# A change to a kernel

A Trainium2 kernel in raw Bass. Each change is traced through the code before it is run; then its result is given, and at the end why.

## The inputs

From the reference program:

~~~python
kernel_name = 'mk_adaln_ffn_d1_seqx_r4_5651e8'
_drawn_inputs = setup_inputs
def setup_inputs(seed: int=0):
    np.random.seed(seed)
    _w = jnp.asarray
    def _rec_inputs():
        import jax
        import jax.numpy as jnp
        _rk = jax.random.key(seed)
        x = 7.22e-05 + 1 * jax.random.normal(jax.random.fold_in(_rk, 1), (8, 512, 256), jnp.float32)
        _lenS = 512 - jax.random.randint(jax.random.fold_in(_rk, 7), (8,), 0, max(1, 512 // 4) + 1, jnp.int32)
        _lenS2 = 512 - jax.random.randint(jax.random.fold_in(_rk, 8), (8,), 0, max(1, 512 // 4) + 1, jnp.int32)
        cond_2048 = 0.997298 + 0.498944 * jax.random.normal(jax.random.fold_in(_rk, 11), (8, 512), jnp.float32)
        return (x, cond_2048)
    x, cond_2048 = _rec_inputs()
    def _L0_cond_setup():
        import jax, jax.numpy as jnp
        import numpy as np
        EPS_IN = 1e-05
        EPS_DM = 1e-08
        def _dcoef(weight, style):
            return jax.lax.rsqrt(jnp.einsum('oi,bi->bo', jnp.square(weight), jnp.square(style)) + EPS_DM)
        key = jax.random.key(seed)
        ks = jax.random.split(key, 7)
        B, S, H = (8, 256, 256)
        lim = 1.0 / np.sqrt(H)
        u = lambda k, shp: jax.random.uniform(k, shp, jnp.float32, -lim, lim)
        return {'x': jax.random.normal(ks[0], (B, S, H), jnp.float32), 'q_weight': u(ks[1], (H, H)), 'k_weight': u(ks[2], (H, H)), 'v_weight': u(ks[3], (H, H)), 'w_weight': u(ks[4], (H, H)), 'u_weight': u(ks[5], (H, H)), 'styles': jax.random.normal(ks[6], (B, 2 * H), jnp.float32) * 0.5 + 1.0, 'num_heads': 16}
    _L0_cond_all = _L0_cond_setup()
    _L0_cond_in = {k: v for k, v in _L0_cond_all.items() if k in ('q_weight', 'k_weight', 'v_weight', 'w_weight', 'u_weight')}
    del _L0_cond_all
    def _L0_ffn_setup():
        import jax, jax.numpy as jnp
        import numpy as np
        INT8_MAX = 127.0
        def _absmax_scale(x, axes):
            amax = jnp.max(jnp.abs(x), axis=axes, keepdims=True)
            return jnp.maximum(amax, 1e-12) / INT8_MAX
        key = jax.random.key(seed)
        k1, k2 = jax.random.split(key)
        lhs = jax.random.normal(k1, (4, 2048, 256), dtype=jnp.float32)
        rhs = jax.random.normal(k2, (256, 256), dtype=jnp.float32)
        return {'lhs': lhs, 'rhs': rhs}
    _L0_ffn_all = _L0_ffn_setup()
    _L0_ffn_in = {k: v for k, v in _L0_ffn_all.items() if k in ('rhs',)}
    del _L0_ffn_all
    return {'x': x, 'cond_2048': cond_2048, 'L0_cond_q_weight': _L0_cond_in['q_weight'], 'L0_cond_k_weight': _L0_cond_in['k_weight'], 'L0_cond_v_weight': _L0_cond_in['v_weight'], 'L0_cond_w_weight': _L0_cond_in['w_weight'], 'L0_cond_u_weight': _L0_cond_in['u_weight'], 'L0_ffn_rhs': _L0_ffn_in['rhs']}
def setup_inputs(seed=0):
    import zlib
    import numpy as np
    out = dict(_drawn_inputs(seed))
    spreads = {}
    factors = {}
    for name, (base, spread) in spreads.items():
        noise = np.random.default_rng([zlib.crc32(name.encode()), seed]).standard_normal(out[name].shape)
        drawn = base * np.exp(spread * noise) if base else spread * noise
        out[name] = jnp.asarray(drawn.astype(out[name].dtype))
    for name, factor in factors.items():
        out[name] = (out[name] * factor).astype(out[name].dtype)
    return out
~~~

## The kernel

This version passes the check below. Parts that the changes do not touch are left out, as marked.

~~~python
from contextlib import ExitStack
import concourse.bass as bass
from concourse import mybir
F32 = mybir.dt.float32
BF16 = mybir.dt.bfloat16
I32 = mybir.dt.int32
ALU = mybir.AluOpType
ACT = mybir.ActivationFunctionType
# ... lines 9 to 14 stand in the diff
Q_PARTS = (0, 0, 1, 1, 0, 2)
K_PARTS = (0, 1, 0, 1, 2, 0)
WQ, WK, WV, WW, WU = range(5)
class Tally:
    def __init__(self, sem):
        self.sem, self.base, self.count = sem, 0, 0
# ... lines 21 to 24 left out
        self.base, self.count = index * per_turn + self.start, 0
    def end_loop(self, turns):
        assert self.count == self.per_turn, (self.count, self.per_turn)
        self.base, self.count = self.start + turns * self.per_turn, 0
def adaln_ffn_kernel(nc, x, cond, wq, wk, wv, ww, wu, rhs, out):
    B, S, H = x.shape
    NH, D = 16, H // 16
    KT = S // P
    HC = H // P
    G = NH // 4
    HG = P // D
    NB = len(Q_PARTS)
    BIAS = NB * D
    ROWS = BIAS + 3
    DV = 32
# ... lines 40 to 43 left out
    NW = 3
    M_USES = NH * KT + 1
    STACK = 4 * NB * 16
    parts_dram = nc.dram_tensor("parts_dram", (4, P, 3, S), BF16).ap()
    shift_dram = nc.dram_tensor("shift_dram", (NH, 3, S), BF16).ap()
    rows_dram = nc.dram_tensor("rows_dram", (B, 3, H), F32).ap()
    ctx = ExitStack()
    with ctx:
        def sb(name, shape, dt=F32):
            return ctx.enter_context(nc.sbuf_tensor(name, shape, dt))
        def sem(name):
# ... lines 55 to 61 stand in the diff
        rhs_q = sb("rhs_q", [P, HC, H], BF16)
# ... lines 63 to 74 stand in the diff
        rows = sb("rows", [P, 4, H])
        xn = sb("xn", [P, KT, H])
        stats = sb("stats", [P, KT, 6])
        mv = sb("mv", [P, KT, 2])
        var_eps = sb("var_eps", [P, KT])
        rstd = sb("rstd", [P, KT])
        col_now = sb("col_now", [P, 4])
# ... lines 82 to 89 stand in the diff
        w_demod = sb("w_demod", [P, 2, HC, H])
        skip = sb("skip", [P, 2, HC, H])
        v_aug = sb("v_aug", [P, 2, KT, NH, DV])
        q_stack = sb("q_stack", [P, 2, NH, S], BF16)
        k_stack = sb("k_stack", [P, 2, NH, S], BF16)
        row_max = sb("row_max", [P, KT, NH])
        shift = sb("shift", [NH, 3, S], BF16)
        shift_rest = sb("shift_rest", [NH, S])
        probs = sb("probs", [P, 2, 4, S])
        o_t = sb("o_t", [P, G, S])
        setup = q_stack[:, 1, :, :].rearrange("p h t -> p (h t)").bitcast(F32)
# ... lines 101 to 106 stand in the diff
        o_nat = sb("o_nat", [P, KT, H])
        o_t2 = sb("o_t2", [P, HC, S])
# ... lines 109 to 144 stand in the diff
        assert len(FULL) == STEP_USES
        def uses(has_a, has_z):
# ... lines 147 to 152 left out
        def run_steps(eng, step, tally=None, per_turn=0):
# ... lines 154 to 163 left out
            step(B - 1, (B - 1) % 2, has_a=False, has_z=True, base=uses_before(B - 1), bank=uses_before(B - 1))
        LAST_Z = uses_before(B - 1) + Z_USES
# ... lines 166 to 178 stand in the diff
            def step(t, par, has_a, has_z, base, bank, prologue=False):
                a = 0 if prologue else t + 1
                pa = 0 if prologue else 1 - par
                if has_a:
                    if not prologue:
                        wait(v_ready, a * 2)
# ... lines 185 to 193 stand in the diff
                        wait(res_added, z)
                    sp.dma_start(x_res[:, :, :], x[z].rearrange("(k p) h -> p k h", p=P)).then_inc(res_loaded, 16)
                if has_a:
                    if not prologue and not (isinstance(t, int) and t == 0):
                        wait(exp_done, t * UNITS)
                    for n in range(4):
                        g, is_k = n // 2, n % 2
                        wait(low_ready, a * 4 + (n + 1))
                        if not prologue:
                            wait(stack_loaded, a * STACK + n * NB * 16)
                        sp.dma_start(parts_dram[n], parts[:, n, :, :]).then_inc(parts_written, 16)
                        wait(parts_written, a * 64 + 16 * (n + 1))
                        stack, which = (k_stack, K_PARTS) if is_k else (q_stack, Q_PARTS)
                        for j in range(NB):
# ... lines 208 to 218 stand in the diff
                if has_z:
                    store(t - 1)
            def store(z):
                wait(res_added, z + 1)
                sp.dma_start(out[z].rearrange("(k p) h -> p k h", p=P), res[:, :, :]).then_inc(out_stored, 16)
            run_steps(sp, step)
            wait(res_added, B - 1)
            sp.dma_start(x_res[:, :, :], x[B - 1].rearrange("(k p) h -> p k h", p=P)).then_inc(res_loaded, 16)
            store(B - 1)
            wait(out_stored, 16 * B)
        @block.gpsimd
# ... lines 230 to 272 stand in the diff
                    for c in range(HC):
                        last = nc.gpsimd.tensor_scalar(wv_scaled[:, c, :], wv_nat[:, c, :], col_now[:, 2 + c:3 + c],
                                                       None, ALU.mult)
# ... lines 276 to 288 stand in the diff
                                                ).then_inc(low_ready, 1)
                if has_z:
                    add_residual(t - 1)
            def add_residual(z):
                pool.wait_ge(res_ready, z + 1)
                pool.wait_ge(res_loaded, z * 16 + 16)
                nc.gpsimd.tensor_tensor(res[:, :, :], res[:, :, :], x_res[:, :, :], ALU.add).then_inc(res_added, 1)
            run_steps(pool, step)
            add_residual(B - 1)
# ... lines 298 to 303 stand in the diff
                if n % 2 == 0:
                    act.wait_ge(col_ready, a + 1)
# ... lines 306 to 313 left out
            def step(t, par, has_a, has_z, base, bank, prologue=False):
                at = uses(has_a, has_z)
# ... lines 316 to 319 left out
                for r in range(ROUNDS):
                    for u in (2 * r, 2 * r + 1):
# ... lines 322 to 324 left out
                        pair = 2 * (u % 2)
# ... lines 326 to 336 left out
        def _(dve):
            chain = Tally(dve_step)
            def link(instruction):
# ... lines 340 to 360 stand in the diff
            link(nc.vector.reciprocal(rhs_inv[:, :], rhs_scale[:, :]))
            for c in range(HC):
# ... lines 363 to 404 stand in the diff
                pa = 0 if prologue else 1 - par
                pz = 1 - par
                def ready(kind, n):
                    use = at[(kind, n)]
                    dve.wait_ge(work_ready, base + (use + 1))
                    return work[:, (bank + use) % NW, :]
                if has_z:
                    z_normalise(ready, pz)
                if has_a:
                    dve.wait_ge(xs_ready, a + 1)
# ... lines 415 to 429 left out
                if has_a:
                    for c in range(HC):
                        link(nc.vector.tensor_copy(x_t[:, pa, c, :], ready("xt", c)))
                        dve.sem_inc(work_freed, 1)
                        dve.sem_inc(xt_ready, 1)
                    if not prologue:
                        dve.wait_ge(low_ready, a * 4)
                    for n in range(4):
# ... lines 438 to 444 stand in the diff
                            dve.wait_ge(col_ready, a + 1)
                            link(nc.vector.scalar_tensor_tensor(rest[:, n, :], bank_qk, col_now[:, g:g + 1],
# ... lines 447 to 469 stand in the diff
                            ready("v", half_v).rearrange("p (k h d) -> p k h d", k=2, d=D),
                            rows[:, 1, :].rearrange("p (h d) -> p h d", d=D).unsqueeze(1).broadcast_to([P, 2, NH, D]),
                            ALU.mult).then_inc(v_ready, 1)
                        dve.wait_ge(v_ready, a * 2 + (half_v + 1))
                        dve.sem_inc(work_freed, 1)
# ... lines 475 to 477 left out
            def row_shift(a):
                dve.wait_ge(flag_ready, a + 1)
                dve.sem_inc(spare, 1)
                small = dve.value_load(flag[0:1, 0:1], min_val=0, max_val=1)
                with dve.If(small == 1):
                    dve.sem_inc(m_freed, M_USES)
                with dve.Else():
                    for k in range(KT):
                        for h in range(NH):
                            n = k * NH + h
# ... lines 488 to 494 stand in the diff
                    nc.vector.scalar_tensor_tensor(shift_rest[:, :], m_t, -1.0, shift[:, 0, :], ALU.mult, ALU.subtract)
                    dve.drain()
# ... lines 497 to 500 left out
                    dve.wait_ge(m_freed, a * M_USES + M_USES)
                    dve.sem_inc(spare, 1)
                dve.sem_inc(shift_ready, 1)
# ... lines 504 to 544 left out
            at = uses(False, True)
            def ready(kind, n):
                use = at[(kind, n)]
                dve.wait_ge(work_ready, LAST_Z + use + 1)
                return work[:, (LAST_Z + use) % NW, :]
# ... lines 550 to 553 left out
        def _(pe):
            def transpose(dst, src, rows=P):
                return nc.tensor.transpose(dst, src, ident[0:rows, 0:rows])
            def claim(n):
# ... lines 558 to 600 stand in the diff
                    last = transpose(bank[:, kc * H + c * P:kc * H + (c + 1) * P], rhs_t[:, c, kc * P:(kc + 1) * P])
            last.then_inc(work_ready, 1)
# ... lines 603 to 605 left out
            last.then_inc(work_ready, 1)
            def step(t, par, has_a, has_z, base, bank, prologue=False):
                at = uses(has_a, has_z)
                a = 0 if prologue else t + 1
                pa = 0 if prologue else 1 - par
                def claimed(kind, n):
                    use = at[(kind, n)]
                    pe.wait_ge(work_freed, base + (use - NW + 1))
                    return work[:, (bank + use) % NW, :]
# ... lines 615 to 656 left out
            def a_fills(a, pa, claimed, uses_done):
                def x_transposed():
                    pe.wait_ge(xn_ready, a + 1)
                    for c in range(HC):
# ... lines 661 to 663 left out
                        last.then_inc(work_ready, 1)
                def projected(kind, g):
                    if kind == "q" and g == 0:
                        pe.wait_ge(xt_ready, a * 2 + 2)
                    bank = claimed(kind, g)
                    m = WQ if kind == "q" else WK
                    for c in range(HC):
# ... lines 671 to 703 stand in the diff
                small = pe.value_load(flag[0:1, 0:1], min_val=0, max_val=1)
                with pe.If(small == 1):
                    pe.sem_inc(m_ready, M_USES)
                with pe.Else():
                    pe.wait_ge(work_freed, uses_done)
                    pe.wait_ge(stack_loaded, a * STACK + STACK)
                    for k in range(KT):
                        for h in range(NH):
                            n = k * NH + h
                            if n >= NW:
                                pe.wait_ge(m_freed, a * M_USES + (n - NW + 1))
# ... lines 715 to 722 left out
            def z_fills(z, pz, claimed):
# ... lines 724 to 737 left out
                def projected(i):
                    if i == 0:
                        pe.wait_ge(ot_ready, z * HC + HC)
                        pe.wait_ge(skip_ready, z + 1)
                        pe.wait_ge(wd_ready, z + 1)
                    bank = claimed("y", i)
                    for k in range(2):
                        tok = slice((2 * i + k) * P, (2 * i + k + 1) * P)
                        operands = [(x_t[:, pz, c, tok], skip[:, pz, c, :]) for c in range(HC)]
                        operands += [(o_t2[:, c, tok], w_demod[:, pz, c, :]) for c in range(HC)]
                        for n, (lhs, right) in enumerate(operands):
                            last = nc.tensor.matmul(bank[:, k * H:(k + 1) * H], lhs, right, start=(n == 0),
                                                    stop=(n == len(operands) - 1))
                    last.then_inc(work_ready, 1)
                def quantised_transposed():
# ... lines 753 to 758 left out
                def int_product(q):
                    if q == 0:
                        pe.wait_ge(yqt_ready, z * HC + HC)
                    bank = claimed("ffn", q)
                    for c in range(HC):
                        last = nc.tensor.matmul(bank[:, 0:H], y_qt[:, c, q * P:(q + 1) * P], rhs_q[:, c, :],
                                                start=(c == 0), stop=(c == HC - 1))
                    last.then_inc(work_ready, 1)
                def pair(f, i, j):
                    def both():
                        f(i)
# ... lines 770 to 784 stand in the diff
    import numpy as _np
# ... lines 786 to 799 left out
~~~

## The check

Each version is built for the chip and then run in the instruction-level simulator with its race detector on. The run must end, and the outputs must be finite and agree with the reference within bounds. A version can fail by a data race, a semaphore race, a deadlock, NaN or inf, wrong values, a read of memory that it has not written, or a refusal by the build. The simulator fills memory that was never written with NaN and refuses most reads of bytes that still belong to an earlier tile. The race detector takes semaphore waits and drains, with what follows from them, as order. Queue order serves between TensorE's matmuls and transposes, except in the row-tile case below; on another engine it does not order a compute instruction's write after an earlier compute instruction's read, whatever the distance. It also counts as data races, when nothing orders them, two engines on one PSUM bank and 32-partition quadrant, reads included; two matmuls from different row tiles of one tiling mode into one bank and quadrant; and two Pool instructions in which different Q7 cores both read or both write the same 16 partitions, the cores being counted from each operand's start partition. A wait on an engine's compute instruction covers its earlier compute instructions. Most reads of SBUF or PSUM bytes last written under another tensor's name are refused, padding included.

## Change 1, to the kernel above

~~~diff
--- before.py
+++ after.py
@@ -9,6 +9,7 @@
 AX = mybir.AxisListType
 P = 128
 INT8_MAX = 127.0
+BF16_ONES = 0x803F80 / 2.0 ** 23
 MAGIC = 1.5 * 2.0 ** 23
 EPS_NORM, EPS_DEMOD, EPS_AMAX = 1e-5, 1e-8, 1e-12
 SAFE_SCORE = 60.0
@@ -55,7 +56,9 @@
             return ctx.enter_context(nc.semaphore(name))
         ident = sb("ident", [P, P])
         ones = sb("ones", [P, P])
-        head_ones = sb("head_ones", [P, HG])
+        head_ones = sb("head_ones", [P, 32])
+        head_ones_b = sb("head_ones_b", [P, 32], BF16)
+        no_shift = sb("no_shift", [NH, 3 * S // 2])
         half = sb("half", [P, 1])
         wv_nat = sb("wv_nat", [P, HC, H])
         w_t = sb("w_t", [P, 5, HC, H])
@@ -63,12 +66,13 @@
         rhs_amax = sb("rhs_amax", [P, HC])
         rhs_scale = sb("rhs_scale", [P, HC])
         rhs_inv = sb("rhs_inv", [P, HC])
-        rhs_diag = sb("rhs_diag", [P, HC, P])
         rhs_scale_row = sb("rhs_scale_row", [P, H])
         cond_nat = sb("cond_nat", [B, 2 * H])
         cond_t = sb("cond_t", [P, 2 * HC, B])
         cond_sq = sb("cond_sq", [P, 2 * HC, B])
-        demod = sb("demod", [P, 3 * HC, B])
+        demod = sb("demod", [P, 5 * HC, B])
+        demod_sum = sb("demod_sum", [P, 5 * HC, B])
+        demod_t = sb("demod_t", [P, 5 * HC, B])
         cols = sb("cols", [P, B, 4])
         demod_rows = sb("demod_rows", [B, 3, H])
         x_sb = sb("x_sb", [P, KT, H])
@@ -82,8 +86,10 @@
         x_t = sb("x_t", [P, 2, HC, S])
         parts = sb("parts", [P, 4, 3, S], BF16)
         rest = sb("rest", [P, 4, S])
-        qk_max = sb("qk_max", [P, 4])
-        qk_prod = sb("qk_prod", [P, 2, HC])
+        squares = sb("squares", [P, 4, S], BF16)
+        norm_max = sb("norm_max", [P, 1])
+        norm_row = sb("norm_row", [1, P])
+        norm_prod = sb("norm_prod", [1, 2, HG])
         bound = sb("bound", [1, 1])
         flag = sb("flag", [1, 1], I32)
         wv_scaled = sb("wv_scaled", [P, HC, H])
@@ -101,6 +107,7 @@
         w_nat = setup[:, 0:5 * HC * H].rearrange("p (m c i) -> p m c i", m=5, c=HC)
         rhs_nat = setup[:, 5 * HC * H:6 * HC * H].rearrange("p (c o) -> p c o", c=HC)
         rhs_t = setup[:, 6 * HC * H:7 * HC * H].rearrange("p (c o) -> p c o", c=HC)
+        rhs_diag = setup[:, 7 * HC * H:7 * HC * H + HC * P].rearrange("p (c o) -> p c o", c=HC)
         w_sq = probs[:, :, :, :].rearrange("p r j t -> p (r j t)")[:, 0:5 * HC * H].rearrange(
             "p (m c i) -> p m c i", m=5, c=HC)
         inv_den = sb("inv_den", [P, KT, NH])
@@ -109,36 +116,38 @@
         amax = sb("amax", [P, KT])
         y_scale = sb("y_scale", [P, KT])
         y_inv = sb("y_inv", [P, KT])
-        y_q = sb("y_q", [P, KT, H])
+        y_q = o_nat
         y_qt = sb("y_qt", [P, HC, S], BF16)
         res = sb("res", [P, KT, H])
         x_res = sb("x_res", [P, KT, H])
         scores = ctx.enter_context(nc.psum_tensor("scores", [P, 4, S], F32))
         o_acc = ctx.enter_context(nc.psum_tensor("o_acc", [P, S], F32))
         work = ctx.enter_context(nc.psum_tensor("work", [P, NW, S], F32))
-        w_loaded, rhs_loaded, cond_loaded = sem("w_loaded"), sem("rhs_loaded"), sem("cond_loaded")
-        rows_stored, rows_loaded = sem("rows_stored"), sem("rows_loaded")
+        w_loaded = [sem(f"w_loaded{m}") for m in range(5)]
+        rhs_loaded, wv_loaded, cond_loaded = sem("rhs_loaded"), sem("wv_loaded"), sem("cond_loaded")
+        rows_stored, rows_loaded, style_loaded = sem("rows_stored"), sem("rows_loaded"), sem("style_loaded")
         x_loaded, res_loaded, out_stored = sem("x_loaded"), sem("res_loaded"), sem("out_stored")
         parts_written, stack_loaded = sem("parts_written"), sem("stack_loaded")
         shift_written, shift_loaded = sem("shift_written"), sem("shift_loaded")
         pool_setup, const_ready = sem("pool_setup"), sem("const_ready")
-        demod_summed, demod_ready = sem("demod_summed"), sem("demod_ready")
+        demod_summed, root_ready, demod_ready = sem("demod_summed"), sem("root_ready"), sem("demod_ready")
+        wt_ready, w_sq_ready, rhs_ready, ones_ready = sem("wt_ready"), sem("w_sq_ready"), sem("rhs_ready"), sem("ones_ready")
         cols_ready, demod_rows_ready = sem("cols_ready"), sem("demod_rows_ready")
         work_ready, work_freed = sem("work_ready"), sem("work_freed")
-        w_sq_ready = sem("w_sq_ready")
         col_ready, xs_ready, wvs_ready, wd_ready = sem("col_ready"), sem("xs_ready"), sem("wvs_ready"), sem("wd_ready")
         var_ready, rstd_ready, xn_ready, xt_ready = sem("var_ready"), sem("rstd_ready"), sem("xn_ready"), sem("xt_ready")
         hi_ready, mid_ready, low_ready = sem("hi_ready"), sem("mid_ready"), sem("low_ready")
-        prod_ready, flag_ready, skip_ready, v_ready = sem("prod_ready"), sem("flag_ready"), sem("skip_ready"), sem("v_ready")
+        squares_ready, norms_summed, norms_ready = sem("squares_ready"), sem("norms_summed"), sem("norms_ready")
+        flag_ready, skip_ready, v_ready = sem("flag_ready"), sem("skip_ready"), sem("v_ready")
         m_ready, m_freed = sem("m_ready"), sem("m_freed")
-        shift_zeroed, shift_ready = sem("shift_zeroed"), sem("shift_ready")
+        shift_ready = sem("shift_ready")
         st_ready, exp_done, pv_done, o_saved = sem("st_ready"), sem("exp_done"), sem("pv_done"), sem("o_saved")
         on_ready, ot_ready, yq_ready, yqt_ready = sem("on_ready"), sem("ot_ready"), sem("yq_ready"), sem("yqt_ready")
         res_ready, res_added = sem("res_ready"), sem("res_added")
         dve_step = sem("dve_step")
         spare = sem("spare")
         FULL = ([("on", q) for q in range(KT)] + [("ot", c) for c in range(HC)] + [("y", 0), ("y", 1)]
-                + [("xt", c) for c in range(HC)] + [("q", 0), ("k", 0), ("q", 1), ("k", 1), ("skip", 0), ("bound", 0),
+                + [("xt", c) for c in range(HC)] + [("q", 0), ("k", 0), ("q", 1), ("k", 1), ("bound", 0), ("skip", 0),
                                                     ("v", 0), ("v", 1)]
                 + [("yqt", c) for c in range(HC)] + [("ffn", q) for q in range(KT)])
         A_KINDS = ("xt", "q", "k", "skip", "bound", "v")
@@ -166,13 +175,19 @@
         block = ctx.enter_context(nc.Block())
         @block.sync
         def _(sp):
-            for m, w in enumerate((wq, wk, wv, ww, wu)):
-                sp.dma_start(w_nat[:, m, :, :], w.rearrange("(c p) i -> p c i", p=P)).then_inc(w_loaded, 16)
-            sp.dma_start(wv_nat[:, :, :], wv.rearrange("(c p) i -> p c i", p=P)).then_inc(rhs_loaded, 16)
-            sp.dma_start(rhs_nat[:, :, :], rhs.rearrange("(c p) o -> p c o", p=P)).then_inc(rhs_loaded, 16)
+            def load_x(a):
+                sp.dma_start(x_sb[:, :, :], x[a].rearrange("(k p) h -> p k h", p=P)).then_inc(x_loaded, 16)
+                sp.dma_start(rows[:, 0, :], cond[a, 0:H].partition_broadcast(P)).then_inc(style_loaded, 16)
+            def load_rows(a):
+                sp.dma_start(rows[:, 1:4, :], rows_dram[a].partition_broadcast(P)).then_inc(rows_loaded, 16)
+            for m, w in ((WQ, wq), (WV, wv), (WU, wu)):
+                sp.dma_start(w_nat[:, m, :, :], w.rearrange("(c p) i -> p c i", p=P)).then_inc(w_loaded[m], 16)
+            load_x(0)
+            sp.dma_start(wv_nat[:, :, :], wv.rearrange("(c p) i -> p c i", p=P)).then_inc(wv_loaded, 16)
             sp.wait_ge(demod_rows_ready, 1)
             sp.dma_start(rows_dram[:, :, :], demod_rows[:, :, :]).then_inc(rows_stored, 16)
             sp.wait_ge(rows_stored, 16)
+            load_rows(0)
             def wait(semaphore, value):
                 sp.wait_ge(semaphore, value)
                 sp.sem_inc(spare, 1)
@@ -185,9 +200,8 @@
                         wait(wd_ready, a)
                         wait(xs_ready, a)
                         wait(skip_ready, a)
-                    sp.dma_start(x_sb[:, :, :], x[a].rearrange("(k p) h -> p k h", p=P)).then_inc(x_loaded, 16)
-                    sp.dma_start(rows[:, 0, :], cond[a, 0:H].partition_broadcast(P)).then_inc(rows_loaded, 16)
-                    sp.dma_start(rows[:, 1:4, :], rows_dram[a].partition_broadcast(P)).then_inc(rows_loaded, 16)
+                        load_x(a)
+                        load_rows(a)
                 if has_z:
                     z = t - 1
                     if not (isinstance(t, int) and t == 1):
@@ -208,11 +222,13 @@
                             sp.dma_start(stack[j * D:(j + 1) * D, pa, g * HG:(g + 1) * HG, :],
                                          parts_dram[n, :, which[j], :].rearrange("(h d) t -> d h t", d=D)
                                          ).then_inc(stack_loaded, 16)
-                    wait(shift_zeroed, a + 1)
-                    wait(shift_ready, a + 1)
-                    if not prologue:
-                        wait(shift_loaded, a * 16)
-                    sp.dma_start(shift_dram[:, :, :], shift[:, :, :]).then_inc(shift_written, 16)
+                    wait(flag_ready, a + 1)
+                    small = sp.value_load(flag[0:1, 0:1], min_val=0, max_val=1)
+                    with sp.If(small == 1):
+                        sp.dma_start(shift_dram[:, :, :], no_shift[:, :].bitcast(BF16)).then_inc(shift_written, 16)
+                    with sp.Else():
+                        wait(shift_ready, a + 1)
+                        sp.dma_start(shift_dram[:, :, :], shift[:, :, :]).then_inc(shift_written, 16)
                     wait(shift_written, a * 16 + 16)
                     sp.dma_start(q_stack[BIAS:ROWS, pa, :, :], shift_dram.rearrange("h j t -> j h t")
                                  ).then_inc(shift_loaded, 16)
@@ -230,43 +246,46 @@
         def _(pool):
             nc.gpsimd.memset(ident[:, :], 0.0).then_inc(pool_setup, 1)
             nc.gpsimd.memset(head_ones[:, :], 1.0).then_inc(pool_setup, 1)
-            nc.gpsimd.memset(half[:, :], -0.5).then_inc(pool_setup, 1)
-            pool.wait_ge(pool_setup, 3)
+            pool.wait_ge(pool_setup, 2)
             nc.gpsimd.affine_select(out=ident[:, :], in_=ident[:, :], compare_op=ALU.not_equal, fill=1.0, base=0,
                                     pattern=[[-1, P]], channel_multiplier=1).then_inc(const_ready, 1)
             nc.gpsimd.affine_select(out=head_ones[:, :], in_=head_ones[:, :], compare_op=ALU.is_ge, fill=0.0, base=0,
-                                    pattern=[[-D, HG]], channel_multiplier=1).then_inc(pool_setup, 1)
+                                    pattern=[[-D, 32]], channel_multiplier=1).then_inc(pool_setup, 1)
+            pool.wait_ge(pool_setup, 3)
+            nc.gpsimd.affine_select(out=head_ones[:, :], in_=head_ones[:, :], compare_op=ALU.is_ge, fill=0.0,
+                                    base=D - 1, pattern=[[D, 32]], channel_multiplier=-1).then_inc(pool_setup, 1)
             pool.wait_ge(pool_setup, 4)
-            nc.gpsimd.affine_select(out=head_ones[:, :], in_=head_ones[:, :], compare_op=ALU.is_ge, fill=0.0,
-                                    base=D - 1, pattern=[[D, HG]], channel_multiplier=-1).then_inc(const_ready, 1)
-            pool.wait_ge(demod_summed, 1)
-            nc.gpsimd.tensor_tensor(demod[:, :, :], demod[:, :, :],
-                                    half[:, :].unsqueeze(2).broadcast_to([P, 3 * HC, B]), ALU.pow
-                                    ).then_inc(demod_ready, 1)
-            pool.wait_ge(demod_summed, 3)
-            nc.gpsimd.tensor_tensor(demod_rows[:, :, :], demod_rows[:, :, :],
-                                    half[0:B, :].unsqueeze(2).broadcast_to([B, 3, H]), ALU.pow
-                                    ).then_inc(demod_ready, 1)
+            nc.gpsimd.tensor_copy(head_ones_b[:, :], head_ones[:, :]).then_inc(const_ready, 1)
+            nc.gpsimd.memset(half[:, :], -0.5).then_inc(pool_setup, 1)
+            nc.gpsimd.memset(ones[:, :], 1.0).then_inc(const_ready, 1)
+            nc.gpsimd.memset(no_shift[:, :], 0.0).then_inc(ones_ready, 1)
+            nc.gpsimd.memset(v_aug[:, :, :, :, :], 1.0).then_inc(ones_ready, 1)
+            pool.wait_ge(pool_setup, 5)
             def step(t, par, has_a, has_z, base, bank, prologue=False):
                 a = 0 if prologue else t + 1
                 pa = 0 if prologue else 1 - par
                 if has_a:
+                    pool.wait_ge(x_loaded, a * 16 + 16)
+                    pool.wait_ge(style_loaded, a * 16 + 16)
+                    if not prologue:
+                        pool.wait_ge(xt_ready, a * 2)
+                    for k in range(KT):
+                        last = nc.gpsimd.tensor_tensor(xn[:, k, :], x_sb[:, k, :], rows[:, 0, :], ALU.mult)
+                    last.then_inc(xs_ready, 1)
+                    if prologue:
+                        pool.wait_ge(xs_ready, 1)
+                        nc.gpsimd.memset(k_stack[BIAS:ROWS, :, :, :].rearrange("p b h t -> p (b h t)").bitcast(F32),
+                                         BF16_ONES).then_inc(ones_ready, 1)
+                        pool.wait_ge(ones_ready, 3)
+                    pool.wait_ge(var_ready, a + 1)
+                    nc.gpsimd.tensor_tensor(rstd[:, :], var_eps[:, :], half[:, :].broadcast_to([P, KT]), ALU.pow).then_inc(rstd_ready, 1)
                     pool.wait_ge(cols_ready, 1)
                     if not prologue:
                         pool.wait_ge(flag_ready, a)
                         pool.wait_ge(low_ready, a * 4)
                     nc.gpsimd.tensor_copy(col_now[:, :], cols[:, a, :]).then_inc(col_ready, 1)
-                    pool.wait_ge(x_loaded, a * 16 + 16)
-                    pool.wait_ge(rows_loaded, a * 32 + 32)
-                    if not prologue:
-                        pool.wait_ge(xt_ready, a * 2)
-                    for k in range(KT):
-                        last = nc.gpsimd.tensor_tensor(xn[:, k, :], x_sb[:, k, :], rows[:, 0, :], ALU.mult)
-                    last.then_inc(xs_ready, 1)
-                    pool.wait_ge(var_ready, a + 1)
-                    nc.gpsimd.tensor_tensor(rstd[:, :], var_eps[:, :], half[:, :].broadcast_to([P, KT]), ALU.pow).then_inc(rstd_ready, 1)
                     pool.wait_ge(col_ready, a + 1)
-                    pool.wait_ge(rhs_loaded, 32)
+                    pool.wait_ge(wv_loaded, 16)
                     if not prologue:
                         pool.wait_ge(skip_ready, a)
                     pool.sem_inc(spare, 1)
@@ -276,13 +295,10 @@
                     last.then_inc(wvs_ready, 1)
                     if has_z:
                         pool.wait_ge(work_ready, base + 8)
+                    pool.wait_ge(rows_loaded, a * 16 + 16)
                     for c in range(HC):
                         last = nc.gpsimd.tensor_tensor(w_demod[:, pa, c, :], w_t[:, WW, c, :], rows[:, 2, :], ALU.mult)
                     last.then_inc(wd_ready, 1)
-                    if not prologue:
-                        pool.wait_ge(shift_written, a * 16)
-                        pool.sem_inc(spare, 1)
-                    nc.gpsimd.memset(shift[:, :, :], 0.0).then_inc(shift_zeroed, 1)
                     for n in range(4):
                         pool.wait_ge(mid_ready, a * 4 + (n + 1))
                         nc.gpsimd.tensor_tensor(parts[:, n, 2, :], rest[:, n, :], parts[:, n, 1, :], ALU.subtract
@@ -298,6 +314,14 @@
         @block.scalar
         def _(act):
             act.dma_start(cond_nat[:, :], cond[:, :]).then_inc(cond_loaded, 16)
+            for m, w in ((WK, wk), (WW, ww)):
+                act.dma_start(w_nat[:, m, :, :], w.rearrange("(c p) i -> p c i", p=P)).then_inc(w_loaded[m], 16)
+            act.dma_start(rhs_nat[:, :, :], rhs.rearrange("(c p) o -> p c o", p=P)).then_inc(rhs_loaded, 16)
+            for m in range(5):
+                act.wait_ge(wt_ready, m + 1)
+                nc.scalar.activation(w_sq[:, m, :, :], w_t[:, m, :, :], ACT.Square).then_inc(w_sq_ready, 1)
+            act.wait_ge(demod_summed, 1)
+            nc.scalar.activation(demod[:, :, :], demod_sum[:, :, :], ACT.Sqrt).then_inc(root_ready, 1)
             def high_part(a, n, base, bank, at, prologue):
                 use = at[("k" if n % 2 else "q", n // 2)]
                 act.wait_ge(work_ready, base + (use + 1))
@@ -340,21 +364,49 @@
                 instruction.then_inc(dve_step, 1)
                 chain.count += 1
                 dve.wait_ge(dve_step, chain.value())
-            link(nc.vector.memset(ones[:, :], 1.0))
-            link(nc.vector.memset(v_aug[:, :, :, :, :], 1.0))
-            link(nc.vector.memset(k_stack[BIAS:ROWS, :, :, :], 1.0))
             def use_wait(n):
                 dve.wait_ge(work_ready, n + 1)
             def bank_of(n):
                 return work[:, n % NW, :]
+            use_wait(0)
+            link(nc.vector.tensor_copy(cond_t[:, :, :], bank_of(0)[:, 0:2 * HC * B].rearrange("p (c b) -> p c b", b=B)))
+            dve.sem_inc(work_freed, 1)
+            link(nc.vector.tensor_tensor(cond_sq[:, :, :], cond_t[:, :, :], cond_t[:, :, :], ALU.mult))
             for m in range(5):
-                use_wait(m)
-                link(nc.vector.tensor_copy(w_t[:, m, :, :], bank_of(m).rearrange("p (c o) -> p c o", c=HC)))
+                use_wait(1 + m)
+                nc.vector.tensor_copy(w_t[:, m, :, :], bank_of(1 + m).rearrange("p (c o) -> p c o", c=HC)
+                                      ).then_inc(wt_ready, 1)
+                dve.wait_ge(wt_ready, m + 1)
                 dve.sem_inc(work_freed, 1)
-                last = nc.vector.tensor_tensor(w_sq[:, m, :, :], w_t[:, m, :, :], w_t[:, m, :, :], ALU.mult)
-            link(last)
-            use_wait(5)
-            link(nc.vector.tensor_copy(rhs_t[:, :, :], bank_of(5).rearrange("p (c k) -> p c k", c=HC)))
+            use_wait(6)
+            link(nc.vector.tensor_scalar(demod_sum[:, :, :],
+                                         bank_of(6)[:, 0:5 * HC * B].rearrange("p (c b) -> p c b", b=B),
+                                         EPS_DEMOD, None, ALU.add))
+            dve.sem_inc(work_freed, 1)
+            dve.sem_inc(demod_summed, 1)
+            dve.wait_ge(root_ready, 1)
+            link(nc.vector.reciprocal(demod[:, :, :], demod[:, :, :]))
+            link(nc.vector.tensor_tensor(demod_t[:, :, :], demod[:, :, :], demod[:, :, :], ALU.mult))
+            link(nc.vector.tensor_tensor(demod_t[:, :, :], demod_t[:, :, :], demod_sum[:, :, :], ALU.mult))
+            link(nc.vector.tensor_scalar(demod_t[:, :, :], demod_t[:, :, :], -0.5, 1.5, ALU.mult, ALU.add))
+            link(nc.vector.tensor_tensor(demod[:, :, :], demod[:, :, :], demod_t[:, :, :], ALU.mult))
+            v_demod = demod[:, WV * HC:(WV + 1) * HC, :]
+            link(nc.vector.tensor_tensor(v_demod, v_demod, cond_t[:, HC:2 * HC, :], ALU.mult))
+            dve.sem_inc(demod_ready, 1)
+            qk_cols = cols[:, :, 0:2].rearrange("p b c -> p c b")
+            nc.vector.tensor_copy(cols[:, :, 2:4].rearrange("p b c -> p c b"), v_demod)
+            link(nc.vector.tensor_tensor(qk_cols, demod[:, 0:HC, :], demod[:, HC:2 * HC, :], ALU.mult))
+            link(nc.vector.tensor_scalar(qk_cols, qk_cols, float(D) ** -0.5, None, ALU.mult))
+            dve.sem_inc(cols_ready, 1)
+            use_wait(7)
+            link(nc.vector.tensor_copy(demod_rows[:, 0:2, :], bank_of(7)[0:B, :].rearrange("b (m o) -> b m o", m=2)))
+            dve.sem_inc(work_freed, 1)
+            use_wait(8)
+            link(nc.vector.tensor_copy(demod_rows[:, 2, :], bank_of(8)[0:B, 0:H]))
+            dve.sem_inc(work_freed, 1)
+            dve.sem_inc(demod_rows_ready, 1)
+            use_wait(9)
+            link(nc.vector.tensor_copy(rhs_t[:, :, :], bank_of(9).rearrange("p (c k) -> p c k", c=HC)))
             dve.sem_inc(work_freed, 1)
             link(nc.vector.tensor_reduce(rhs_amax[:, :], rhs_t[:, :, :], AX.X, ALU.max, apply_absolute_value=True))
             link(nc.vector.tensor_scalar(rhs_scale[:, :], rhs_amax[:, :], EPS_AMAX, 1.0 / INT8_MAX, ALU.max, ALU.mult))
@@ -363,42 +415,16 @@
                 link(nc.vector.tensor_scalar(rhs_t[:, c, :], rhs_t[:, c, :], rhs_inv[:, c:c + 1], -INT8_MAX,
                                              ALU.mult, ALU.max))
             link(nc.vector.tensor_scalar(rhs_t[:, :, :], rhs_t[:, :, :], INT8_MAX, MAGIC, ALU.min, ALU.add))
-            dve.wait_ge(const_ready, 2)
+            dve.wait_ge(const_ready, 3)
             for c in range(HC):
                 last = nc.vector.tensor_scalar(rhs_diag[:, c, :], ident[:, :], rhs_scale[:, c:c + 1], None, ALU.mult)
-            last.then_inc(w_sq_ready, 1)
-            use_wait(6)
-            link(nc.vector.tensor_copy(cond_t[:, :, :], bank_of(6)[:, 0:2 * HC * B].rearrange("p (c b) -> p c b", b=B)))
-            dve.sem_inc(work_freed, 1)
-            nc.vector.tensor_tensor(cond_sq[:, :, :], cond_t[:, :, :], cond_t[:, :, :], ALU.mult).then_inc(w_sq_ready, 1)
-            use_wait(7)
-            link(nc.vector.tensor_scalar(demod[:, :, :], bank_of(7)[:, 0:3 * HC * B].rearrange("p (c b) -> p c b", b=B),
-                                         EPS_DEMOD, None, ALU.add))
-            dve.sem_inc(work_freed, 1)
-            dve.sem_inc(demod_summed, 1)
-            use_wait(8)
-            nc.vector.tensor_scalar(demod_rows[:, 0:2, :], bank_of(8)[0:B, :].rearrange("b (m o) -> b m o", m=2),
-                                    EPS_DEMOD, None, ALU.add).then_inc(demod_summed, 1)
-            use_wait(9)
-            nc.vector.tensor_scalar(demod_rows[:, 2, :], bank_of(9)[0:B, 0:H], EPS_DEMOD, None, ALU.add
-                                    ).then_inc(demod_summed, 1)
-            dve.wait_ge(demod_summed, 3)
-            dve.sem_inc(work_freed, 2)
-            dve.wait_ge(demod_ready, 2)
-            qk_cols = cols[:, :, 0:2].rearrange("p b c -> p c b")
-            v_cols = cols[:, :, 2:4].rearrange("p b c -> p c b")
-            link(nc.vector.tensor_tensor(qk_cols, demod[:, 0:HC, :], demod[:, HC:2 * HC, :], ALU.mult))
-            link(nc.vector.tensor_scalar(qk_cols, qk_cols, float(D) ** -0.5, None, ALU.mult))
-            link(nc.vector.tensor_tensor(v_cols, demod[:, 2 * HC:3 * HC, :], cond_t[:, HC:2 * HC, :], ALU.mult))
-            dve.sem_inc(cols_ready, 1)
-            dve.wait_ge(cond_loaded, 16)
-            nc.vector.tensor_tensor(demod_rows[:, 0, :], demod_rows[:, 0, :], cond_nat[:, H:2 * H], ALU.mult
-                                    ).then_inc(demod_rows_ready, 1)
+            last.then_inc(rhs_ready, 1)
             use_wait(10)
             nc.vector.tensor_scalar(rhs_q[:, :, :], bank_of(10).rearrange("p (c o) -> p c o", c=HC), MAGIC, None,
                                     ALU.subtract).then_inc(work_freed, 1)
             use_wait(11)
             nc.vector.tensor_copy(rhs_scale_row[:, :], bank_of(11)[:, 0:H]).then_inc(work_freed, 1)
+            dve.wait_ge(ones_ready, 3)
             def step(t, par, has_a, has_z, base, bank, prologue=False):
                 at = uses(has_a, has_z)
                 a = 0 if prologue else t + 1
@@ -438,7 +464,6 @@
                         g = n // 2
                         bank_qk = ready("k" if n % 2 else "q", g)
                         dve.wait_ge(hi_ready, a * 4 + (n + 1))
-                        nc.vector.tensor_reduce(qk_max[:, n:n + 1], bank_qk, AX.X, ALU.max, apply_absolute_value=True)
                         if n % 2:
                             link(nc.vector.tensor_tensor(rest[:, n, :], bank_qk, parts[:, n, 0, :], ALU.subtract))
                         else:
@@ -447,23 +472,29 @@
                                                                 parts[:, n, 0, :], ALU.mult, ALU.subtract))
                         dve.sem_inc(work_freed, 1)
                         nc.vector.tensor_copy(parts[:, n, 1, :], rest[:, n, :]).then_inc(mid_ready, 1)
-                    for g in range(HC):
-                        last = nc.vector.tensor_tensor(qk_prod[:, 0, g:g + 1], qk_max[:, 2 * g:2 * g + 1],
-                                                       qk_max[:, 2 * g + 1:2 * g + 2], ALU.mult)
-                    link(last)
-                    nc.vector.tensor_tensor(qk_prod[:, 1, :], qk_prod[:, 0, :], col_now[:, 0:2], ALU.mult
-                                            ).then_inc(prod_ready, 1)
+                        last = nc.vector.tensor_tensor(squares[:, n, :], parts[:, n, 0, :], parts[:, n, 0, :], ALU.mult)
+                    last.then_inc(squares_ready, 1)
+                    ready_bound = at[("bound", 0)]
+                    norms = work[:, (bank + ready_bound) % NW, :]
+                    dve.wait_ge(norms_summed, a + 1)
+                    nc.vector.reduce_max(norm_max[:, :], norms, AX.X).then_inc(norms_ready, 1)
+                    link(nc.vector.tensor_copy(norm_row[:, :], ready("bound", 0)[0:1, 0:P]))
+                    dve.sem_inc(work_freed, 1)
+                    by_group = norm_row[:, :].rearrange("o (g w) -> o g w", g=HC)
+                    link(nc.vector.tensor_tensor(norm_prod[:, :, :], by_group[:, :, 0:HG], by_group[:, :, 32:32 + HG],
+                                                 ALU.mult))
+                    link(nc.vector.tensor_reduce(bound[:, :], norm_prod[:, :, :], AX.XY, ALU.max))
+                    if not prologue:
+                        dve.wait_ge(m_ready, a * M_USES)
+                        dve.wait_ge(shift_written, a * 16)
+                    nc.vector.tensor_scalar(flag[:, :], bound[:, :], SAFE_SCORE * SAFE_SCORE, None, ALU.is_le
+                                            ).then_inc(flag_ready, 1)
+                    dve.wait_ge(rows_loaded, a * 16 + 16)
                     nc.vector.tensor_tensor(skip[:, pa, :, :], ready("skip", 0).rearrange("p (c o) -> p c o", c=HC),
                                             rows[:, 3, :].unsqueeze(1).broadcast_to([P, HC, H]), ALU.mult
                                             ).then_inc(skip_ready, 1)
                     dve.wait_ge(skip_ready, a + 1)
                     dve.sem_inc(work_freed, 1)
-                    link(nc.vector.reduce_max(bound[:, :], ready("bound", 0)[0:1, 0:NH], AX.X))
-                    dve.sem_inc(work_freed, 1)
-                    if not prologue:
-                        dve.wait_ge(m_ready, a * M_USES)
-                    nc.vector.tensor_scalar(flag[:, :], bound[:, :], SAFE_SCORE, None, ALU.is_le
-                                            ).then_inc(flag_ready, 1)
                     for half_v in range(2):
                         nc.vector.tensor_tensor(
                             v_aug[:, pa, 2 * half_v:2 * half_v + 2, :, 0:D],
@@ -488,7 +519,6 @@
                             dve.wait_ge(m_ready, a * M_USES + (n + 1))
                             nc.vector.reduce_max(row_max[:, k, h:h + 1], work[:, n % NW, :], AX.X).then_inc(m_freed, 1)
                     dve.wait_ge(m_ready, a * M_USES + M_USES)
-                    dve.wait_ge(shift_zeroed, a + 1)
                     m_t = work[0:NH, 0, :]
                     nc.vector.tensor_scalar(shift[:, 0, :], m_t, -1.0, None, ALU.mult)
                     dve.drain()
@@ -558,43 +588,44 @@
                 if n >= NW:
                     pe.wait_ge(work_freed, n - NW + 1)
                 return work[:, n % NW, :]
-            pe.wait_ge(const_ready, 2)
+            pe.wait_ge(const_ready, 3)
+            pe.wait_ge(cond_loaded, 16)
+            bank = claim(0)
+            for c in range(2 * HC):
+                last = transpose(bank[:, c * B:(c + 1) * B], cond_nat[:, c * P:(c + 1) * P], rows=B)
+            last.then_inc(work_ready, 1)
             for m in range(5):
-                pe.wait_ge(w_loaded, 16 * 5)
-                bank = claim(m)
+                pe.wait_ge(w_loaded[m], 16)
+                bank = claim(1 + m)
                 for oc in range(HC):
                     for c in range(HC):
                         last = transpose(bank[:, c * H + oc * P:c * H + (oc + 1) * P],
                                          w_nat[:, m, oc, c * P:(c + 1) * P])
                 last.then_inc(work_ready, 1)
-            pe.wait_ge(rhs_loaded, 32)
-            bank = claim(5)
+            bank = claim(6)
+            for m in range(5):
+                pe.wait_ge(w_sq_ready, m + 1)
+                style = 0 if m <= WV else HC
+                for g in range(HC):
+                    for c in range(HC):
+                        last = nc.tensor.matmul(bank[:, (m * HC + g) * B:(m * HC + g + 1) * B],
+                                                w_sq[:, m, c, g * P:(g + 1) * P], cond_sq[:, style + c, :],
+                                                start=(c == 0), stop=(c == HC - 1))
+            last.then_inc(work_ready, 1)
+            pe.wait_ge(demod_ready, 1)
+            for n, ms in ((7, (WV, WW)), (8, (WU,))):
+                bank = claim(n)
+                for i, m in enumerate(ms):
+                    for g in range(HC):
+                        last = transpose(bank[0:B, i * H + g * P:i * H + (g + 1) * P], demod[:, m * HC + g, :])
+                last.then_inc(work_ready, 1)
+            pe.wait_ge(rhs_loaded, 16)
+            bank = claim(9)
             for kc in range(HC):
                 for c in range(HC):
                     last = transpose(bank[:, c * H + kc * P:c * H + (kc + 1) * P], rhs_nat[:, kc, c * P:(c + 1) * P])
             last.then_inc(work_ready, 1)
-            pe.wait_ge(cond_loaded, 16)
-            bank = claim(6)
-            for c in range(2 * HC):
-                last = transpose(bank[:, c * B:(c + 1) * B], cond_nat[:, c * P:(c + 1) * P], rows=B)
-            last.then_inc(work_ready, 1)
-            pe.wait_ge(w_sq_ready, 2)
-            bank = claim(7)
-            for m in range(3):
-                for g in range(HC):
-                    for c in range(HC):
-                        last = nc.tensor.matmul(bank[:, (m * HC + g) * B:(m * HC + g + 1) * B],
-                                                w_sq[:, m, c, g * P:(g + 1) * P], cond_sq[:, c, :],
-                                                start=(c == 0), stop=(c == HC - 1))
-            last.then_inc(work_ready, 1)
-            for n, ms in ((8, (WV, WW)), (9, (WU,))):
-                bank = claim(n)
-                for i, m in enumerate(ms):
-                    style = 0 if m == WV else HC
-                    for c in range(HC):
-                        last = nc.tensor.matmul(bank[0:B, i * H:(i + 1) * H], cond_sq[:, style + c, :],
-                                                w_sq[:, m, c, :], start=(c == 0), stop=(c == HC - 1))
-                last.then_inc(work_ready, 1)
+            pe.wait_ge(rhs_ready, 1)
             bank = claim(10)
             for c in range(HC):
                 for kc in range(HC):
@@ -671,33 +702,37 @@
                         last = nc.tensor.matmul(bank, w_t[:, m, c, g * P:(g + 1) * P], x_t[:, pa, c, :],
                                                 start=(c == 0), stop=(c == HC - 1))
                     last.then_inc(work_ready, 1)
-                def skip_matrix():
+                def norms_and_skip_matrix():
+                    pe.wait_ge(squares_ready, a + 1)
+                    norms = claimed("bound", 0)
+                    for n in range(4):
+                        last = nc.tensor.matmul(norms[32 * n:32 * (n + 1), :], head_ones_b[:, :], squares[:, n, :],
+                                                start=True, stop=True)
+                    last.then_inc(norms_summed, 1)
                     pe.wait_ge(wvs_ready, a + 1)
                     bank = claimed("skip", 0)
                     for hc in range(HC):
                         for c in range(HC):
                             last = nc.tensor.matmul(bank[:, hc * H:(hc + 1) * H], wv_scaled[:, c, hc * P:(hc + 1) * P],
                                                     w_t[:, WU, c, :], start=(c == 0), stop=(c == HC - 1))
+                    pe.wait_ge(norms_ready, a + 1)
+                    last = transpose(norms[0:1, 0:P], norm_max[:, :])
+                    last.then_inc(work_ready, 2)
+                def values(i):
+                    bank = claimed("v", i)
+                    for k in range(2):
+                        tile = 2 * i + k
+                        for c in range(HC):
+                            last = nc.tensor.matmul(bank[:, k * H:(k + 1) * H],
+                                                    x_t[:, pa, c, tile * P:(tile + 1) * P],
+                                                    w_t[:, WV, c, :], start=(c == 0), stop=(c == HC - 1))
                     last.then_inc(work_ready, 1)
-                    pe.wait_ge(prod_ready, a + 1)
-                    bank = claimed("bound", 0)
-                    for g in range(HC):
-                        last = nc.tensor.matmul(bank[0:1, g * HG:(g + 1) * HG], qk_prod[:, 1, g:g + 1], head_ones[:, :],
-                                                start=True, stop=True)
-                    last.then_inc(work_ready, 1)
-                def values():
-                    for i in range(2):
-                        bank = claimed("v", i)
-                        for k in range(2):
-                            tile = 2 * i + k
-                            for c in range(HC):
-                                last = nc.tensor.matmul(bank[:, k * H:(k + 1) * H],
-                                                        x_t[:, pa, c, tile * P:(tile + 1) * P],
-                                                        w_t[:, WV, c, :], start=(c == 0), stop=(c == HC - 1))
-                        last.then_inc(work_ready, 1)
+                def values_and_maxima():
+                    values(1)
                     row_maxima(a, pa, uses_done)
                 return {6: x_transposed, 7: lambda: projected("q", 0), 8: lambda: projected("k", 0),
-                        9: lambda: projected("q", 1), 10: lambda: projected("k", 1), 11: skip_matrix, 12: values}
+                        9: lambda: projected("q", 1), 10: lambda: projected("k", 1), 11: norms_and_skip_matrix, 12: lambda: values(0),
+                        13: values_and_maxima}
             def row_maxima(a, pa, uses_done):
                 pe.wait_ge(flag_ready, a + 1)
                 pe.sem_inc(spare, 1)
@@ -770,15 +805,15 @@
                         f(j)
                     return both
                 return {1: pair(to_natural, 0, 1), 2: pair(to_natural, 2, 3), 3: to_features,
-                        4: lambda: projected(0), 5: lambda: projected(1), 13: quantised_transposed,
-                        14: pair(int_product, 0, 1), 15: pair(int_product, 2, 3)}
+                        4: lambda: projected(0), 5: lambda: projected(1), 14: quantised_transposed,
+                        15: lambda: [int_product(q) for q in range(KT)]}
             run_steps(pe, step)
             values_of(B - 1, (B - 1) % 2, ROUNDS - 1, True)
             at = uses(False, True)
             fills = z_fills(B - 1, (B - 1) % 2, lambda kind, n: claim(LAST_Z + at[(kind, n)]))
             for r in sorted(fills):
                 fills[r]()
-DVE_LINKS = 68
+DVE_LINKS = 70
 _INS = ['x', 'cond_2048', 'L0_cond_q_weight', 'L0_cond_k_weight', 'L0_cond_v_weight', 'L0_cond_w_weight',
         'L0_cond_u_weight', 'L0_ffn_rhs']
 def kernel(**inputs):
~~~

### Trace

1. The diff in order.
 - Constants and SBUF: `BF16_ONES`; `head_ones` 32 wide; new `head_ones_b`, `no_shift`, `demod_sum`, `demod_t`, `squares`, `norm_*`. `rhs_diag` moves into `setup`, and `y_q = o_nat`.
 - Semaphores and `FULL`: `w_loaded` is split by matrix; `style_loaded`, `wt_ready`, `root_ready`, `ones_ready` and the norm semaphores are new; `shift_zeroed` goes; "bound" precedes "skip".
 - SP: early `load_x(0)` and `load_rows(0)`, an If on `flag`, and the `shift_loaded` wait removed.
 - Pool: new setup memsets, `rstd` before `col_now`, no shift memset.
 - ACT: three more loads, squares, Sqrt.
 - DVE: reordered setup, Newton step, `squares`, norm bound.
 - PE: setup uses renumbered, `norms_and_skip_matrix`, values split over rounds 12 and 13, `DVE_LINKS` 70.

2. Space. Bytes per partition after the change:
 - `ident` to `half` 4292; `wv_nat`, `w_t`, `rhs_q` 13312; rhs statistics and row 1048; cond and demod tensors, `cols`, `demod_rows` 6464. Running total 25116.
 - `x_sb`, `rows`, `xn` 12288, small statistics 176, `x_t` 8192, `parts` 12288, `rest` 8192, `squares` 4096, norm tensors with `bound` and `flag` 588: 70936.
 - `wv_scaled`, `w_demod`, `skip` 10240, `v_aug` 16384, both stacks 65536: 163096.
 - `row_max`, `shift`, `shift_rest` 5376, `probs` 16384, `o_t` 8192, `inv_den` 256, `o_nat`, `o_t2` 8192, `amax`/`y_scale`/`y_inv` 48, `y_qt` 2048, `res`, `x_res` 8192: 211784.
 
 The Trainium skill's SBUF page gives about 208 KiB usable. The remainder is about 1,000; padding the dozen or so tiny tensors to 32 bytes costs about 300. It fits.

3. Alias `rhs_diag`. It covers fp32 columns 3584 to 3840 of 4096 in `q_stack[:, 1]`, beside `rhs_t` ending at 3584. The first stack DMA into parity 1 is for a=1, behind `low_ready` and hence PE work after use 11. No overlap in time.

4. Alias `y_q = o_nat`. Does quantised y overwrite attention output still being transposed? DVE consumes the "ot" and "y" banks before quantising, so PE has finished reading `o_nat`. The next step's `o_nat` write follows DVE's use of "yqt". The bodies are left out, but these ready waits are what feed them.

5. Setup uses. Use 0 is cond, 1–5 weights, 6 sums, 7 and 8 rows, 9 rhs, 10 and 11 as before: 12 in all. `claim(6)` needs 4 freed, `claim(9)` needs 7, `claim(10)` needs 8, each given by DVE in order. `cond_sq` is linked before any `wt_ready`, so PE sees it through ACT's `w_sq_ready`. ACT's later writes to `probs` follow `demod_summed`, hence PE's reads of `w_sq`.

6. Demod numerics. Sqrt, reciprocal and one Newton factor 1.5 − 0.5·r²·s give the inverse root. `v_demod` is multiplied by the second style and serves both `cols` 2:4 and row 0, matching the removed products. WW and WU use the second style and WQ, WK, WV the first. Every dependent pair is linked; the unlinked `cols` copy is covered by the next link.

7. Pool setup. `pool_setup` reaches 5 through two memsets, two selects and `half`; `const_ready` reaches 3. The `k_stack` memset starts at partition 96, so its cores differ from full-width instructions. `wait_ge(xs_ready, 1)` stands before and `wait_ge(ones_ready, 3)` after, isolating it. 0x803F80/2²³ has fp32 bits 0x3F803F80, two bf16 ones. DVE waits `ones_ready` 3 before its steps, which covers `v_aug` and `no_shift`; Pool reaches it from `x_loaded` and `style_loaded` alone, so no cycle forms.

8. Norm bank. In a full step "bound" is use 14 and "skip" 15. Claims need `base+12` and `base+13`, both freed by k0 and q1. Four matmuls of K=128 and M=32 write partitions 0, 32, 64, 96: distinct column tiles, one row tile, all 128 rows written. DVE reads after `norms_summed`; PE transposes into the same bank only after `norms_ready`. `work_ready` then rises by 2, so DVE waits of 15 and 16 are both met after skip and transpose. v0 needs `base+14` (k1) and v1 `base+15` (bound): no circular wait.

9. Bound value. `norm_row` is grouped as 64 columns per g, with q at 0:8 and k at 32:40. Unused head columns are zero but outside the slices. The largest |q|²|k|² against 3600 bounds scores at about 60 by Cauchy-Schwarz; bf16 rounding shifts it slightly and exp remains finite.

10. Reuse across steps. `squares` is rewritten after `norms_summed` of the previous a. ACT rewrites `parts` hi after `col_ready`, which Pool gives after `flag_ready` a, past the squares reads. Pool rewrites `col_now` after `low_ready` a·4, its own completion past the `wv_scaled` reads.

11. Shift path. Is `shift_dram` overwritten while the previous load reads it? PE must have that load before scores at step t=a−1, ahead of round 11, whose transpose leads to `flag_ready` a+1, which SP waits. The score wait itself is left out, but it orders bias rows PE reads. `shift` is rewritten after DVE's `shift_written` a·16 wait, which also covers SP's flag read. Both branches add 16. In Else, DVE writes `shift`, so zeroing is not needed. The source `no_shift` viewed as bf16 is [16, 1536] against [16, 3, 512]; counts and row order agree, and the Trainium skill does not say that ranks must match.

12. Rows and x. `rows_loaded` is 16 per step and both readers wait a·16+16: Pool before `w_demod`, DVE before skip and v. SP reloads only after `v_ready`, `wd_ready`, `xs_ready`, `skip_ready`.

13. Link count. Per step, two links go and three come: +1. 68 = 2·34, and the parity argument fits two steps a turn, so 70 = 2·35. The loop lines are left out; the arithmetic agrees.

14. Rounds. Row maxima now run in round 13 and still before "yqt" in 14; round 15 claims four ffn banks, freed by DVE in the same order. No new cycle shows.

15. Forecast: no certain fault was traced. The riskiest new access is the `norms` bank shared by PE and DVE, closed by `pe.wait_ge(norms_ready, a + 1)`. What remains is the rank difference of the `no_shift` DMA and the tight space. A pass is expected.

Verdict before the run: it passes the check (chance of passing: 77 in 100).

### Result

The version passed the check.

## Why change 1 passed

A near version failed with a data race:

~~~text
RaceCondition: Serialization hazard (Pool instruction with Q7 core 6 writing SBUF partitions 96-111 then Pool instruction with Q7 core 0 writing SBUF partitions 96-111): the earlier instruction is Pool instruction #19 and engine Pool is only synchronized with Pool instructions through #12 when the current instruction issues; two Q7 cores both reading, or both writing, the same 16 SBUF partitions at the same time can corrupt data and hang the Pool engine (seen on trn2 hardware). Make the Pool engine wait for the earlier instruction's completion before it issues the current one.
Earlier instruction:
[cut]
~~~

From that version to this one:

~~~diff
--- before.py
+++ after.py
@@ -274,6 +274,8 @@
                     last.then_inc(xs_ready, 1)
                     if prologue:
+                        pool.wait_ge(xs_ready, 1)
                         nc.gpsimd.memset(k_stack[BIAS:ROWS, :, :, :].rearrange("p b h t -> p (b h t)").bitcast(F32),
                                          BF16_ONES).then_inc(ones_ready, 1)
+                        pool.wait_ge(ones_ready, 3)
                     pool.wait_ge(var_ready, a + 1)
                     nc.gpsimd.tensor_tensor(rstd[:, :], var_eps[:, :], half[:, :].broadcast_to([P, KT]), ALU.pow).then_inc(rstd_ready, 1)
~~~

The easiest place to break is the `k_stack[BIAS:ROWS, ...]` memset, which the change moves from the Vector engine to Pool. `BIAS` is 6 · 16 = 96, so this operand starts at partition 96 and Q7 core 0 serves partitions 96-111. In the `xn` products just before it and the `rstd` power just after it, both starting at partition 0, core 6 serves those partitions.

The rule comes from the check and the message: two cores may not both write the same 16 partitions unless a wait or an explicit drain separates the Pool instructions. The Trainium skill's GPSIMD page adds that consecutive Pool instructions are no barrier between cores.

The near version lacks `pool.wait_ge(xs_ready, 1)` and `pool.wait_ge(ones_ready, 3)`. Its message names core 6, then core 0, writing 96-111, with Pool known complete only through #12 while the earlier instruction is #19. The later instruction is the memset, the only Pool write in this code that starts at partition 96 and so gives core 0 partitions 96-111. The message gives no operand names, so that the earlier one is an `xn` product is read from the order of the code.

Here the first wait covers all four products, since `xs_ready` rises on the last one. The second holds `rstd` until the memset is done: `no_shift`, `v_aug` and `k_stack` make 3. No run shows a version with only one of the two waits (not run).

On a chip. No chip run of this version is shown, and a pass in the simulator leaves that open.

The trace in hindsight. Step 7 decided it: it saw that the memset's cores differ and named both waits around it. Step 15 then ranked the `norms` bank as riskiest, though the near run failed at the memset.

Step 14 is false in "claims four ffn banks": `NW` is 3, so round 15 makes four claims over three banks, one reused. The space terms recount to 211784 bytes with about 1,000 left, and the claim thresholds in steps 5 and 8 agree.

Steps 4 and 11 rest partly on left-out lines, and step 13 infers two steps a turn. The pass settles, for the build and simulator, the space, the [16, 1536] source view and `DVE_LINKS = 70`.

To carry over. When an instruction on a partition slice moves to Pool, count the Q7 cores from its start partition and check that a completion wait or an explicit drain separates it from each Pool neighbour in which another core does the same kind of access, read or write, on the same 16 partitions.
